# A change to a kernel

A Trainium2 kernel in raw Bass. Each change is traced through the code before it is run; then its result is given, and at the end why.

## The inputs

From the reference program:

~~~python
kernel_name = 'mk_adj_ffn_d2_adj_r2_13e86f'
~~~

The reference program's inputs, by name, type and shape:

~~~text
x: float32 [128, 128, 128]
adj: int32 [128, 128]
L0_gnn_W: float32 [128, 128]
L0_gnn_a: float32 [256, 1]
L0_ffn_gamma: float32 [128]
L0_ffn_beta: float32 [128]
L0_ffn_Wr: float32 [128, 8]
L0_ffn_br: float32 [8]
L0_ffn_W1: float32 [8, 128, 256]
L0_ffn_b1: float32 [8, 256]
L0_ffn_W2: float32 [8, 256, 128]
L0_ffn_b2: float32 [8, 128]
L1_gnn_W: float32 [128, 128]
L1_gnn_a: float32 [256, 1]
L1_ffn_router_w: float32 [32, 128]
L1_ffn_router_b: float32 [32]
L1_ffn_W1: float32 [32, 128, 32]
L1_ffn_b1: float32 [32, 32]
L1_ffn_W2: float32 [32, 32, 128]
L1_ffn_b2: float32 [32, 128]
~~~

## The kernel

This version passes the check below. Parts that the changes do not touch are left out, as marked.

~~~python
from contextlib import ExitStack
import concourse.bass as bass
from concourse import mybir
F32 = mybir.dt.float32
BF16 = mybir.dt.bfloat16
I32 = mybir.dt.int32
U32 = mybir.dt.uint32
ALU = mybir.AluOpType
ACT = mybir.ActivationFunctionType
AX = mybir.AxisListType
P = 128
NGRAPH = 128
G = 4
T = G * P
NG = NGRAPH // G
NTOK = NGRAPH * P
E0, H0 = 8, 256
E1, H1 = 32, 32
EPS = 1e-5
SLOPE = (0.2, 0.01)
MASKED = -(2.0 ** 100)
REGION = NTOK + 2 * P
NB = (E0 * (E0 - 1) // 2, E1)
NTILE = (NTOK // P + NB[0] - 1, NTOK // P + NB[1])
QUADS = NTILE[1] // 4
DUMMY = (NB[0] // 2 * REGION, NB[1] // 2 * REGION)
ROW = 132
WLO, WHI, RS, ID = 128, 129, 130, 131
NOWHERE = 1 << 20
EW = H0 + 2
PW = 2 * EW
VW = H1 + 1 + P
NX, NS, ND = 7, 10, 4
BATCH = ([(0, 2), (2, 2)] + [(4 * b, 4) for b in range(1, NG // 4 - 1)] + [(NG - 4, 2), (NG - 2, 2)],
         [(2 * b, 2) for b in range(NG // 2)])
ORDER = [(l * NG + g, k) for l in range(2) for g, k in BATCH[l]]
OF_GROUP = {g + d: b for b, (g, k) in enumerate(ORDER) for d in range(k)}
LAST = {g + k - 1: b for b, (g, k) in enumerate(ORDER)}
def parts(b):
    g, k = ORDER[b]
    i = g % NG + k - 1 + 6
    if k < 4:
        return i, i, i, i + 1
    return (i, i + 1, i + 2, i + 3) if i < NG - 1 else (i, i + 1, i + 1, i + 2)
PART = [[{parts(b)[p]: b for b in range(len(ORDER)) if ORDER[b][0] // NG == l} for p in range(4)] for l in range(2)]
RB = 4 * G
LOGITS = (T - G * E0, T - G * E1)
def program(nc, x, adj, W_0, a_0, gamma, beta, Wr, br, W1_0, b1_0, W2_0, b2_0,
            W_1, a_1, rw, rb, W1_1, b1_1, W2_1, b2_1, out):
    with ExitStack() as ctx:
        def sb(name, shape, dt=F32):
            return ctx.enter_context(nc.sbuf_tensor(name, shape, dt))
        sems = {}
        def sem(name):
            if name not in sems:
                sems[name] = ctx.enter_context(nc.semaphore(name))
            return sems[name]
        def after(eng, name, n, per=1, k=None):
            if n >= 0:
                eng.wait_ge(sem(name), per * n + (per if k is None else k))
        bank = [ctx.enter_context(nc.psum_tensor(f"bank{i}", [P, T], F32)) for i in range(8)]
        TP, XP, HB, SM = bank[0], bank[1], bank[4], bank[7]
        SB, AB = bank[2:4], bank[5:7]
        xs0 = nc.dram_tensor("xs0", [DUMMY[0] + P, ROW], F32, kind="Internal").ap()
        xs1 = nc.dram_tensor("xs1", [DUMMY[1] + P, ROW], F32, kind="Internal").ap()
        xs = (xs0, xs1)
        x2d = nc.dram_tensor("x2d", [NTOK, P], F32, kind="Internal").ap()
        vpd = nc.dram_tensor("vpd", [E1 * P, VW], F32, kind="Internal").ap()
        wpd = nc.dram_tensor("wpd", [NB[0] * P, PW], F32, kind="Internal").ap()
# ... lines 70 to 74 left out
        below = sb("below", [P, P], BF16)
        sel96 = sb("sel96", [96, P], BF16)
        cmat = sb("cmat", [P, P])
        eps = sb("eps", [P, 2, 2 * G])
        neghalf = sb("neghalf", [P, 2 * G])
        mask = [sb(f"mask{l}", [P, P], BF16) for l in range(2)]
        wraw = [sb(f"wraw{l}", [P, P + 2]) for l in range(2)]
        wcat = [sb(f"wcat{l}", [P, P]) for l in range(2)]
# ... lines 83 to 104 left out
        iota = sb("iota", [P, E1 + 1])
# ... lines 106 to 113 left out
        xb = [sb(f"xb{s}", [P, G, P]) for s in range(NX)]
        xs_ = sb("xs_", [P, G, P])
        xT = sb("xT", [P, T])
        x1T = sb("x1T", [P, T])
        st = {k: sb(f"st{k}", [P, G, 6]) for k in "AC"}
        mv = sb("mv", [P, 2, G, 2])
        ve = sb("ve", [P, 2 * G])
        rstd = [sb(f"rstd{s}", [P, 2 * G]) for s in range(2)]
        hg = [sb(f"hg{s}", [P, T]) for s in range(3)]
        nmax = sb("nmax", [P, G])
        nm = sb("nm", [P, G])
        p1 = sb("p1", [P, G, P])
        p2 = sb("p2", [P, G, P])
        pm = sb("pm", [P, G, P])
        pt = sb("pt", [P, T])
        rsum = sb("rsum", [P, G])
        rinv = [sb(f"rinv{s}", [P, G]) for s in range(3)]
# ... lines 131 to 133 left out
        stag = [sb(f"stag{s}", [P, G, ROW]) for s in range(NS)]
# ... lines 135 to 138 left out
        ma = sb("ma", [P, RB])
        mb = sb("mb", [P, RB])
        k1 = sb("k1", [P, RB])
        k2 = sb("k2", [P, RB])
        sd = sb("sd", [P, RB])
        hd = sb("hd", [P, RB])
        th = sb("th", [P, RB])
        ka = sb("ka", [P, RB])
        kb = sb("kb", [P, RB])
        kc = sb("kc", [P, RB])
        pid = sb("pid", [P, RB])
        oh = sb("oh", [P, RB * NB[0]], BF16)
        base = [sb(f"base{s}", [P, E1]) for s in range(2)]
# ... lines 152 to 176 left out
        with ExitStack() as early:
            def raw(name, shape, dt=F32):
                return early.enter_context(nc.sbuf_tensor(name, shape, dt))
# ... lines 180 to 189 left out
        NXI, NW, NO = 16, 6, 8
        with ExitStack() as first_mixture:
            def fm(name, shape):
                return first_mixture.enter_context(nc.sbuf_tensor(name, shape, F32))
# ... lines 194 to 200 left out
        TX = [bank[0][:, 0:P], bank[1][:, 0:P]]
        HID = [bank[2][:, :].rearrange("p (j s) -> p j s", j=4), bank[3][:, :].rearrange("p (j s) -> p j s", j=4)]
        YB = [bank[4][:, 0:2 * P], bank[5][:, 0:2 * P]]
        NXQ, NOQ, NVQ = 8, 4, 5
# ... lines 205 to 209 left out
        TQ, HQ, YQ = bank[0], bank[1:3], bank[3:5]
        def numbers(engine, ap, top):
            return nc.values_load_multi_w_load_instructions(
                ap, engines=[engine], min_val=0, max_val=top,
                skip_runtime_bounds_check_because="the table is made from counts of rows")[1]
        def column(engine, l, k, t, top):
            n = min(8, NTILE[l] - t)
            return numbers(engine, tab[l][2 * k + t // P:2 * k + t // P + 1, t % P:t % P + n], top)
        def g4(t):
            return t[:, :].rearrange("p (g f) -> p g f", g=G)
# ... lines 220 to 222 left out
            def const(name, dst_, src):
                sp.dma_start(dst_, src).then_inc(sem(name), 16)
            def load(n):
                l, g = divmod(n, NG)
                after(sp, "x1", n - NX)
                sp.dma_start(xb[n % NX][:, :, :], xg[l][g]).then_inc(sem(f"x_in{n % NX}"), 16)
            def fills(l, half):
                sp.wait_ge(sem("fill_row"), l + 1)
                for r in numbers(mybir.EngineType.SP, filli[l][0:1, 16 * half:min(16 * half + 16, NB[l])], DUMMY[l] - P):
                    sp.dma_start(xs[l][bass.ds(r, P), :], pad[:, :]).then_inc(sem(f"filled{l}"), 16)
            def scattered(l):
                for s in range(NS):
                    uses = sum(1 for n in range((l + 1) * NG) if n % NS == s)
                    sp.wait_ge(sem(f"scattered{s}"), 16 * G * uses)
                sp.wait_ge(sem(f"filled{l}"), 16 * (NB[l] + 1))
# ... lines 238 to 314 left out
        def _(pool):
            pool.memset(ident[:, :], 0.0).then_inc(sem("zeroed"), 1)
            pool.wait_ge(sem("zeroed"), 1)
            pool.affine_select(out=ident[:, :], in_=ident[:, :], compare_op=ALU.not_equal, fill=1.0, base=0,
                               pattern=[[-1, P]], channel_multiplier=1).then_inc(sem("ident"), 1)
            pool.memset(neghalf[:, :], -0.5)
            pool.memset(eps[:, :, 0:G], EPS)
            pool.memset(eps[:, 0, G:], EPS * EPS / (1.0 + EPS))
            pool.memset(eps[:, 1, G:], EPS)
            pool.iota(revi[:, :], pattern=[[-1, E1]], base=E1, channel_multiplier=0)
            pool.iota(iotai[:, :], pattern=[[1, E1 + 1]], base=0, channel_multiplier=0)
            pool.iota(tcoli[:, :], pattern=[[P, 2]], base=0, channel_multiplier=1)
            pool.iota(regi[:, :], pattern=[[REGION, E1 // 2]], base=0, channel_multiplier=0).then_inc(sem("iotas"), 1)
            pool.memset(vt[:, :, :], 0.0).then_inc(sem("vt_zero"), 1)
            pool.memset(onesb[:, :], 1.0).then_inc(sem("onesb"), 1)
# ... lines 330 to 332 left out
                               pattern=[[1, P]], channel_multiplier=-1)
            pool.wait_ge(sem("pad"), 1)
            pool.memset(pad[:, ID:ID + 1].bitcast(I32), NOWHERE).then_inc(sem("pad"), 1)
            def spreads(l, i):
                n = l * NG + i
                e = l * (NG + 5) + i
                c = slice(0 if i < NG else G, 2 * G if i >= 5 else G)
                if i < NG:
                    after(pool, "momentsA", n)
                    after(pool, "xn_g", n - 2)
                if i >= 5:
                    after(pool, "momentsC", n - 5)
                    after(pool, "rstdC", n - 6)
                after(pool, "rstd", e - 1)
                pool.tensor_tensor(ve[:, c], mv[:, :, :, :].rearrange("p k g v -> p (k g) v")[:, c, 1],
                                   eps[:, l, c], ALU.add).then_inc(sem("var_eps"), 1)
                after(pool, "var_eps", e)
                pool.tensor_tensor(rstd[e % 2][:, c], ve[:, c], neghalf[:, c], ALU.pow).then_inc(sem("rstd"), 1)
                if i >= 5:
                    m = n - 5
                    s = m % NS
                    if m >= NS:
                        pool.wait_ge(sem(f"scattered{s}"), 16 * G * (m // NS))
                    after(pool, "rstd", e)
                    pool.tensor_copy(stag[s][:, :, RS], rstd[e % 2][:, G:]).then_inc(sem("rstdC"), 1)
                    pool.iota(stag[s][:, :, ID].bitcast(I32), pattern=[[P, G]], base=T * (i - 5),
                              channel_multiplier=1).then_inc(sem("ids"), 1)
            def scatter(n, half):
                l, g = divmod(n, NG)
                s, b = n % NS, OF_GROUP[n]
                after(pool, "dst", b)
                after(pool, "ids", n)
                for q in (2 * half, 2 * half + 1):
                    c = (n - ORDER[b][0]) * G + q
                    pool.indirect_dma_start(out=xs[l], out_offset=bass.IndirectOffsetOnAxis(ap=dst[b % ND][:, c:c + 1], axis=0),
                                            in_=stag[s][:, q, :], in_offset=None).then_inc(sem(f"scattered{s}"), 16)
            def graph_layer(l):
                leave = {}
                step = 0
                for g, k in BATCH[l]:
                    for d in range(k):
                        step = max(step + 1, parts(OF_GROUP[l * NG + g])[3])
                        leave[step] = g + d
                for i in range(max(leave) + 1):
                    if i < NG + 5:
                        spreads(l, i)
                    if i in leave:
                        scatter(l * NG + leave[i], 0)
                        scatter(l * NG + leave[i], 1)
            graph_layer(0)
            for t in range(NTILE[0]):
                after(pool, "ob", t)
# ... lines 385 to 396 left out
        def _(dve):
            links = [0]
            def link(op):
                op.then_inc(sem("link"), 1)
                links[0] += 1
                dve.wait_ge(sem("link"), links[0])
            def stats(k, n, src):
                l, g = divmod(n, NG)
                if k == "A":
                    after(dve, "var_eps", l * (NG + 5) + g - 1)
                elif n:
                    after(dve, "var_eps", l * (NG + 5) + g + 4 if g else NG + 4)
                for q in range(G):
                    last = dve.bn_stats(st[k][:, q, :], src[:, q, 0:P])
                link(last)
                for q in range(G):
                    last = dve.bn_aggr(mv[:, "AC".index(k), q, :], st[k][:, q, :])
                last.then_inc(sem(f"moments{k}"), 1)
# ... lines 415 to 434 left out
            def routing_weights(part):
                if part == 0:
                    dve.wait_ge(sem("route_in"), 16 * 6)
                    link(dve.tensor_scalar(gk[:, :], gcol[:, :], (1.0 + EPS) ** -0.5, None, ALU.mult))
                    dve.tensor_scalar(wrg[:, :], wr_sb[:, :], gk[:, 0:1], None, ALU.mult).then_inc(sem("gk"), 1)
                elif part == 1:
                    dve.wait_ge(sem("rwT_ps"), 1)
                    dve.tensor_copy(rwT[:, :], SM[:, 0:E1]).then_inc(sem("rwT"), 1)
                else:
                    dve.wait_ge(sem("wrc_ps"), 1)
                    dve.tensor_copy(wrc[0][:, :], SM[:, 0:E0])
                    dve.tensor_copy(wrc[1][:, :], SM[:, E0:E0 + E1])
                    dve.tensor_tensor(cl[0][:, :], SM[:, E0 + E1:E0 + E1 + E0], brrow[:, :], ALU.add).then_inc(sem("wrc"), 1)
# ... lines 448 to 453 left out
                dve.wait_ge(sem("iotas"), 1)
# ... lines 455 to 466 left out
            def second_bias(part):
                v = b2s[:, :, 0:P]
                def e8(t, lo, hi):
                    return t[lo:hi, :].rearrange("p (e d) -> p e d", e=E0)
                if part == 0:
                    dve.wait_ge(sem("b2_in"), 16)
                    link(dve.tensor_scalar(b2r[:, :], b2raw[:, :], -1.0, None, ALU.add))
                    link(dve.tensor_copy(b2h[:, :], b2r[:, :]))
                elif part == 1:
                    dve.tensor_copy(v[0:32, :, :], e8(b2h, 0, 32))
                    link(dve.tensor_tensor(b2raw[:, :], b2r[:, :], b2h[:, :], ALU.subtract))
                elif part == 2:
                    link(dve.tensor_copy(b2h[:, :], b2raw[:, :]))
                    dve.tensor_copy(v[32:64, :, :], e8(b2h, 32, 64))
                else:
                    link(dve.tensor_tensor(b2r[:, :], b2raw[:, :], b2h[:, :], ALU.subtract))
                    dve.tensor_copy(v[64:96, :, :], e8(b2r, 64, 96)).then_inc(sem("b2s"), 1)
            def expert_weights(part):
# ... lines 485 to 491 left out
                elif part == 1:
                    dve.wait_ge(sem("b1_ps"), 1)
                    dve.tensor_tensor(b1t[:, :], AB[1][0:E0 * 2, 0:P], b1row[:, :], ALU.add).then_inc(sem("b1t"), 1)
                else:
                    dve.wait_ge(sem("b1_ps"), 2)
                    dve.tensor_copy(w1c[:, :, H0:EW], AB[1][:, P:P + E0 * 2].rearrange("p (e c) -> p e c", e=E0)).then_inc(sem("w1c"), 1)
            def weights(n):
                after(dve, "exps", n)
                after(dve, "pt_ps", n - 1)
                after(dve, "er", n - 3)
                for q in range(G):
                    last = dve.scalar_tensor_tensor(pm[:, q, :], p1[:, q, :], 0.0, p2[:, q, :], ALU.max, ALU.max,
                                                    accum_out=rsum[:, q:q + 1])
                last.then_inc(sem("pm"), 1)
                after(dve, "pm", n)
                dve.reciprocal(rinv[n % 3][:, :], rsum[:, :]).then_inc(sem("rinv"), 1)
            def residual(n):
                l = n // NG
                after(dve, "er", n)
                if n >= NS:
                    dve.wait_ge(sem(f"scattered{n % NS}"), 16 * G * (n // NS))
                to = stag[n % NS][:, :, 0:P]
                if l == 0:
                    link(dve.scalar_tensor_tensor(qq[:, :, :], ee[:, :, :], 1.0, xb[n % NX][:, :, :], ALU.min, ALU.add))
                    dve.tensor_tensor(to, qq[:, :, :], rl[:, :, :], ALU.add).then_inc(sem("x1"), 1)
                else:
                    dve.tensor_tensor(to, xb[n % NX][:, :, :], rl[:, :, :], ALU.add).then_inc(sem("x1"), 1)
            def scores(n):
                l = n // NG
                after(dve, "s_ps", n)
                after(dve, "exps", n - 1)
                link(dve.reduce_max(nmax[:, :], g4(SB[n % 2]), AX.X, negate=True))
                dve.scalar_tensor_tensor(nm[:, :], nmax[:, :], SLOPE[l], nmax[:, :], ALU.mult, ALU.min).then_inc(sem("nm"), 1)
            def ge3(t, k, E):
                return t[:, 0:k * G * E].rearrange("p (g e) -> p g e", e=E)
            def logits(n):
                E = (E0, E1)[n // NG]
                g, k = ORDER[OF_GROUP[n]]
                after(dve, "lg_ps", n)
                after(dve, "rstdC", n)
                o = (n - g) * G
                dve.tensor_tensor(ge3(lgb, k, E)[:, o:o + G, :], SM[:, LOGITS[n // NG]:LOGITS[n // NG] + G * E].rearrange("p (g e) -> p g e", g=G),
                                  stag[n % NS][:, :, RS:RS + 1].broadcast_to([P, G, E]), ALU.mult).then_inc(sem("lg"), 1)
            def wide(c, k, E):
                return c[:, 0:k * G].unsqueeze(2).broadcast_to([P, k * G, E])
            def rows(t, k, E):
                return t[:, 0:E].unsqueeze(1).broadcast_to([P, k * G, E])
            def best(src, k, E, r, m, key):
                a, c = ge3(la, k, E), ge3(lk, k, E)
                link(dve.reduce_max(m[:, 0:k * G], src, AX.X))
                link(dve.tensor_tensor(a, src, wide(m, k, E), ALU.is_ge))
                link(dve.tensor_tensor(c, a, rows(r, k, E), ALU.mult))
                link(dve.reduce_max(key[:, 0:k * G], c, AX.X))
            def first0(b, k):
                E = E0
                L = ge3(lg, k, E)
                link(dve.tensor_tensor(L, ge3(lgb, k, E), rows(cl[0], k, E), ALU.add))
                best(L, k, E, rev[0], ma, k1)
            def second0(b, k):
                E = E0
                L = ge3(lg, k, E)
                link(dve.tensor_tensor(ge3(la, k, E), rows(rev[0], k, E), wide(k1, k, E), ALU.is_equal))
                link(dve.scalar_tensor_tensor(L, ge3(la, k, E), -1e38, L, ALU.mult, ALU.add))
                best(L, k, E, rev[0], mb, k2)
            def pair0(b, k):
                w = k * G
                dve.tensor_tensor(ka[:, 0:w], k1[:, 0:w], k2[:, 0:w], ALU.max)
                dve.tensor_tensor(kb[:, 0:w], k1[:, 0:w], k2[:, 0:w], ALU.min)
                dve.tensor_tensor(sd[:, 0:w], k1[:, 0:w], k2[:, 0:w], ALU.is_gt)
                after(dve, "th", b - 1)
                link(dve.tensor_tensor(hd[:, 0:w], ma[:, 0:w], mb[:, 0:w], ALU.subtract))
                dve.scalar_tensor_tensor(hd[:, 0:w], sd[:, 0:w], 0.5, hd[:, 0:w], ALU.subtract, ALU.mult).then_inc(sem("hd"), 1)
                link(dve.tensor_scalar(kc[:, 0:w], ka[:, 0:w], -0.5, 1.5, ALU.mult, ALU.add))
                link(dve.tensor_tensor(kc[:, 0:w], kc[:, 0:w], ka[:, 0:w], ALU.mult))
                link(dve.scalar_tensor_tensor(pid[:, 0:w], kc[:, 0:w], NB[0] - 1.0, kb[:, 0:w], ALU.add, ALU.subtract))
                after(dve, "rank_ps", b - 1)
                dve.tensor_tensor(ge3(oh, k, NB[0]), rows(iota, k, NB[0]), wide(pid, k, NB[0]), ALU.is_equal).then_inc(sem("oh"), 1)
            def route1(b, k):
                E = E1
                link(dve.tensor_tensor(ge3(lg, k, E), ge3(lgb, k, E), rows(cl[1], k, E), ALU.add))
                best(ge3(lg, k, E), k, E, rev[1], ma, k1)
                after(dve, "rank_ps", b - 1)
                dve.tensor_tensor(ge3(oh, k, E), rows(rev[1], k, E), wide(k1, k, E), ALU.is_equal).then_inc(sem("oh"), 1)
            def places(b):
                g, k = ORDER[b]
                l, w = g // NG, k * G
                B = NB[l]
                after(dve, "rank_ps", b)
                r = SM[:, 0:(w + 1) * B].rearrange("p (g e) -> p g e", e=B)
                old, new = base[b % 2], base[(b + 1) % 2]
                dve.tensor_tensor(new[:, 0:B], old[:, 0:B], r[:, w, :], ALU.add).then_inc(sem("base"), 1)
                dve.tensor_tensor(ge3(pos, k, B), r[:, 0:w, :], old[:, 0:B].unsqueeze(1).broadcast_to([P, w, B]),
                                  ALU.add).then_inc(sem("ranks_read"), 1)
                if l == 0:
                    after(dve, "th", b)
                    for h in range(k):
                        s = (g + h) % NS
                        t = th[:, h * G:(h + 1) * G]
                        dve.tensor_scalar(stag[s][:, :, WLO], t, 0.5, 0.5, ALU.mult, ALU.add)
                        dve.tensor_scalar(stag[s][:, :, WHI], t, -0.5, 0.5, ALU.mult, ALU.add)
                after(dve, "ranks_read", b)
                link(dve.tensor_tensor(ge3(posoh, k, B), ge3(pos, k, B), ge3(oh, k, B), ALU.mult))
                if b >= ND:
                    for m in range(ORDER[b - ND][0], sum(ORDER[b - ND])):
                        dve.wait_ge(sem(f"scattered{m % NS}"), 16 * G * (m // NS + 1))
                with nc.allow_low_precision(reason="row numbers are whole and below 2**24"):
                    dve.reduce_sum(dst[b % ND][:, 0:w], ge3(posoh, k, B), AX.X,
                                   apply_absolute_value=True).then_inc(sem("dst"), 1)
                after(dve, "base", b)
            def tile_table(l):
                B = NB[l]
# ... lines 603 to 651 left out
            def graph_layer(l):
                at = 0 if l == 0 else len(BATCH[0])
                for i in range(NG + 8):
                    n = l * NG + i
                    if l == 0 and 1 <= i <= 4:
                        if i <= 3:
                            routing_weights(i - 1)
                            expert_weights(i - 1)
                        if i == 1:
                            tables()
                    if i == 1:
                        dve.tensor_copy(base[at % 2][:, 0:NB[l]],
                                        first[l][:, :, :].rearrange("p a b -> p (a b)")).then_inc(sem("base0"), 1)
                        after(dve, "base0", l)
                    if 0 < n and i < NG:
                        dve.wait_ge(sem(f"x_in{n % NX}"), 16 * (n // NX + 1))
                        stats("A", n, xb[n % NX])
                    if l == 0 and 1 <= i <= 4:
                        second_bias(i - 1)
                    if i in PART[l][3]:
                        places(PART[l][3][i])
                    if 0 <= i - 6 < NG:
                        logits(n - 6)
                        if n - 6 in LAST:
                            after(dve, "lg", n - 6)
                    if l == 0:
                        for p, part in enumerate((first0, second0, pair0)):
                            if i in PART[0][p]:
                                b = PART[0][p][i]
                                part(b, ORDER[b][1])
                    elif i in PART[1][0]:
                        b = PART[1][0][i]
                        route1(b, ORDER[b][1])
                    if 0 <= i - 1 < NG:
                        scores(n - 1)
                    if 0 <= i - 2 < NG:
                        weights(n - 2)
                    if 0 <= i - 4 < NG:
                        residual(n - 4)
                        after(dve, "x1", n - 4)
                        stats("C", n - 4, stag[(n - 4) % NS])
                tile_table(l)
            graph_layer(0)
            def scaled(t):
                dve.wait_ge(sem(f"xi_in{t % NXI}"), 16 * (t // NXI + 1))
                after(dve, "xn_ps", t - 2)
                dve.tensor_scalar(xn[t % 2][:, :], xi[t % NXI][:, 0:P], xi[t % NXI][:, RS:RS + 1], None,
                                  ALU.mult).then_inc(sem("xn"), 1)
# ... lines 700 to 719 left out
            for i in range(QUADS + 2):
# ... lines 721 to 727 left out
                if j >= 0:
# ... lines 729 to 731 left out
                    dve.scalar_tensor_tensor(oq[j % NOQ][:, :, :], YQ[j % 2][:, :].rearrange("p (g f) -> p g f", g=G), 0.0, xq[j % NXQ][:, :, 0:P], ALU.max,
                                             ALU.add).then_inc(sem("oq"), 1)
        @block.scalar
        def _(act):
            act.wait_ge(sem("ident"), 1)
            act.activation(identb[:, :], ident[:, :], ACT.Copy).then_inc(sem("identb"), 1)
            def spare(k):
                after(act, "spare_ps", k)
                if k < 4:
                    act.activation(w1c[:, 2 * k:2 * k + 2, 0:H0], HB[:, :].rearrange("p (e h) -> p e h", e=2),
                                   ACT.Copy).then_inc(sem("spare"), 1)
                else:
                    act.wait_ge(sem("v2_in"), 16 * 3)
                    act.activation(vt[:, (k - 4) * 16:(k - 3) * 16, 0:H1], HB[:, :].rearrange("p (e h) -> p e h", e=16),
                                   ACT.Copy).then_inc(sem("spare"), 1)
            def graph_layer(l):
                for i in range(NG + 8):
                    n = l * NG + i
                    if l == 0 and 3 <= i < 9:
                        spare(i - 3)
                    if 0 <= i - 1 < NG:
                        after(act, "tx_ps", n - 1)
                        after(act, "s_ps", n - 2)
                        act.activation(xT[:, :], TP[:, :], ACT.Copy).then_inc(sem("xT"), 1)
                    if l == 0 and i - 1 in PART[0][2]:
                        b = PART[0][2][i - 1]
                        after(act, "hd", b)
                        act.activation(th[:, 0:ORDER[b][1] * G], hd[:, 0:ORDER[b][1] * G], ACT.Tanh).then_inc(sem("th"), 1)
                    if 0 <= i - 2 < NG:
                        m = n - 2
                        after(act, "nm", m)
                        after(act, "pm", m - 1)
                        S = g4(SB[m % 2])
                        for q in range(G):
                            act.activation(p1[:, q, :], S[:, q, :], ACT.Exp, bias=nm[:, q:q + 1])
                            last = act.activation(p2[:, q, :], S[:, q, :], ACT.Exp, bias=nm[:, q:q + 1], scale=SLOPE[l])
                        last.then_inc(sem("exps"), 1)
                    if 0 <= i - 4 < NG:
                        m = n - 4
                        after(act, "att_ps", m)
                        after(act, "rinv", m)
                        after(act, "x1", m - 1)
                        for q in range(G):
                            z = AB[m % 2][:, q * P:(q + 1) * P]
                            if l == 0:
                                act.activation(ee[:, q, :], z, ACT.Exp, scale=rinv[m % 3][:, q:q + 1])
                            last = act.activation(rl[:, q, :], z, ACT.Relu, scale=rinv[m % 3][:, q:q + 1])
                        last.then_inc(sem("er"), 1)
                    if 0 <= i - 5 < NG:
                        after(act, "x1_ps", n - 5)
                        after(act, "lg_ps", n - 6)
                        act.activation(x1T[:, :], XP[:, :], ACT.Copy).then_inc(sem("x1T"), 1)
                    if i < NG:
                        act.wait_ge(sem(f"x_in{n % NX}"), 16 * (n // NX + 1))
                        after(act, "rstd", l * (NG + 5) + i)
                        after(act, "tx_ps", n - 1)
                        for q in range(G):
                            last = act.activation(xs_[:, q, :], xb[n % NX][:, q, :], ACT.Copy, scale=rstd[(l * (NG + 5) + i) % 2][:, q:q + 1])
                        last.then_inc(sem("xn_g"), 1)
                    if 0 <= i - 1 < NG:
                        m = n - 1
                        after(act, "h_ps", m)
                        after(act, "att_ps", m - 3)
                        act.activation(hg[m % 3][:, :], HB[:, :], ACT.Copy).then_inc(sem("hg"), 1)
                    if 0 <= i - 2 < NG:
                        after(act, "pt_ps", n - 2)
                        after(act, "att_ps", n - 3)
                        act.activation(pt[:, :], XP[:, :], ACT.Copy).then_inc(sem("pt"), 1)
            def fills(l):
                act.wait_ge(sem("fill_row"), l + 1)
                for r in numbers(mybir.EngineType.Activation, filli[l][0:1, 16:NB[l]], DUMMY[l] - P):
                    act.dma_start(xs[l][bass.ds(r, P), :], pad[:, :]).then_inc(sem(f"filled{l}"), 16)
# ... lines 804 to 809 left out
                    c = (j // 2) * EW + H0 + j % 2
                    last = act.activation(hT[t % 2][:, j, :], HID[t % 2][:, j, :], ACT.Gelu, bias=wt[t % NW][:, c:c + 1])
                last.then_inc(sem("gelu"), 1)
            graph_layer(1)
            fills(1)
            for i in range(QUADS + 1):
                j = i
# ... lines 817 to 829 left out
        def _(pe):
# ... lines 831 to 836 left out
            def routing_weights(part):
                if part == 0:
                    pe.wait_ge(sem("route_in"), 16 * 6)
                    pe.transpose(SM[:, 0:E1], rw_row[:, :], ident[0:E1, 0:E1]).then_inc(sem("rwT_ps"), 1)
                    return
                pe.wait_ge(sem("gk"), 1)
                pe.wait_ge(sem("rwT"), 1)
                pe.matmul(SM[:, 0:E0], cmat[:, :], wrg[:, :], start=True, stop=False, skip_group_check=True)
                pe.matmul(SM[:, E0:E0 + E1], cmat[:, :], rwT[:, :], start=False, stop=False, skip_group_check=True)
                pe.matmul(SM[:, E0 + E1:E0 + E1 + E0], bcol[:, 0:1].broadcast_to([P, P]), wr_sb[:, :], start=False, stop=True,
                          skip_group_check=True).then_inc(sem("wrc_ps"), 1)
            def first_bias(part):
                if part == 0:
                    pe.wait_ge(sem("w1_in"), 16 * 2)
                    pe.wait_ge(sem("bdiag"), 1)
                    for k in range(E0 * 2):
                        last = pe.matmul(AB[1][0:E0 * 2, 0:P], bdiag[:, k, :], w1raw[:, k * P:(k + 1) * P], start=(k == 0),
                                         stop=(k == E0 * 2 - 1))
                    last.then_inc(sem("b1_ps"), 1)
                else:
                    pe.wait_ge(sem("b1t"), 1)
                    pe.transpose(AB[1][:, P:P + E0 * 2], b1t[:, :], ident[0:E0 * 2, 0:E0 * 2]).then_inc(sem("b1_ps"), 1)
            def spare(k):
                if k < 4:
                    pe.wait_ge(sem("w1g"), 1)
                    pe.matmul(HB[:, :], cmat[:, :], w1g[:, k * T:(k + 1) * T], start=True, stop=True).then_inc(sem("spare_ps"), 1)
                else:
                    pe.wait_ge(sem("v_in"), 16)
                    pe.matmul(HB[:, :], cmat[:, :], v1raw[:, (k - 4) * T:(k - 3) * T], start=True,
                              stop=True).then_inc(sem("spare_ps"), 1)
            def turn(to, src, done):
                for q in range(G):
                    last = pe.transpose(to[:, q * P:(q + 1) * P], src[:, q, 0:P], ident[:, :])
                last.then_inc(sem(done), 1)
            def graph_layer(l):
                E = (E0, E1)[l]
                B = NB[l]
                for i in range(NG + 8):
                    n = l * NG + i
                    if 0 <= i - 1 < NG:
# ... lines 877 to 886 left out
                            last = pe.matmul(HB[:, c], xT[:, c], wcat[l][:, :], start=(q == 0), stop=(q == G - 1),
                                             skip_group_check=True)
                        last.then_inc(sem("h_ps"), 1)
                        after(pe, "exps", m - 2)
                        S = SB[m % 2]
                        pe.matmul(g4(S), identb[:, :], mask[l][:, :].unsqueeze(1).broadcast_to([P, G, P]), start=True,
                                  stop=False, skip_group_check=True)
# ... lines 894 to 897 left out
                                  skip_group_check=True).then_inc(sem("s_ps"), 1)
# ... lines 899 to 934 left out
                                             start=False, stop=(q == w - 1), skip_group_check=True)
                        last.then_inc(sem("rank_ps"), 1)
                    if 0 <= i - 2 < NG:
                        after(pe, "pm", n - 2)
                        after(pe, "x1T", min(n - 5, l * NG + NG - 1) if i >= 5 else l * NG - 1)
                        turn(XP, pm, "pt_ps")
                    if i < NG:
                        after(pe, "xn_g", n)
                        after(pe, "xT", n - 1)
# ... lines 944 to 1016 left out
_INS = ["x", "adj", "L0_gnn_W", "L0_gnn_a", "L0_ffn_gamma", "L0_ffn_beta", "L0_ffn_Wr", "L0_ffn_br", "L0_ffn_W1",
        "L0_ffn_b1", "L0_ffn_W2", "L0_ffn_b2", "L1_gnn_W", "L1_gnn_a", "L1_ffn_router_w", "L1_ffn_router_b",
        "L1_ffn_W1", "L1_ffn_b1", "L1_ffn_W2", "L1_ffn_b2"]
def kernel(**inputs):
# ... lines 1021 to 1025 left out
    for name in _INS:
        a = np.ascontiguousarray(inputs[name])
        arrays[f"in_{name}"] = a
        args.append(nc.dram_tensor(f"in_{name}", a.shape, mybir.dt.from_np(a.dtype), kind="ExternalInput").ap())
    o = nc.dram_tensor("out", [NGRAPH, P, P], F32, kind="ExternalOutput").ap()
# ... lines 1031 to 1034 left out
~~~

## The check

Each version is built for the chip and then run in the instruction-level simulator with its race detector on. The run must end, and the outputs must be finite and agree with the reference within bounds. A version can fail by a data race, a semaphore race, a deadlock, NaN or inf, wrong values, a read of memory that it has not written, or a refusal by the build. The simulator fills memory that was never written with NaN and refuses most reads of bytes that still belong to an earlier tile. The race detector takes semaphore waits and drains, with what follows from them, as order. Queue order serves between TensorE's matmuls and transposes, except in the row-tile case below; on another engine it does not order a compute instruction's write after an earlier compute instruction's read, whatever the distance. It also counts as data races, when nothing orders them, two engines on one PSUM bank and 32-partition quadrant, reads included; two matmuls from different row tiles of one tiling mode into one bank and quadrant; and two Pool instructions in which different Q7 cores both read or both write the same 16 partitions, the cores being counted from each operand's start partition. A wait on an engine's compute instruction covers its earlier compute instructions. Most reads of SBUF or PSUM bytes last written under another tensor's name are refused, padding included.

## Change 1, to the kernel above

~~~diff
--- before.py
+++ after.py
@@ -75,8 +75,7 @@
         below = sb("below", [P, P], BF16)
         sel96 = sb("sel96", [96, P], BF16)
         cmat = sb("cmat", [P, P])
-        eps = sb("eps", [P, 2, 2 * G])
-        neghalf = sb("neghalf", [P, 2 * G])
+        eps = sb("eps", [P, 2])
         mask = [sb(f"mask{l}", [P, P], BF16) for l in range(2)]
         wraw = [sb(f"wraw{l}", [P, P + 2]) for l in range(2)]
         wcat = [sb(f"wcat{l}", [P, P]) for l in range(2)]
@@ -117,14 +116,13 @@
         x1T = sb("x1T", [P, T])
         st = {k: sb(f"st{k}", [P, G, 6]) for k in "AC"}
         mv = sb("mv", [P, 2, G, 2])
-        ve = sb("ve", [P, 2 * G])
-        rstd = [sb(f"rstd{s}", [P, 2 * G]) for s in range(2)]
+        lv = sb("lv", [P, 2, G])
+        rstd = [sb(f"rstd{s}", [P, G]) for s in range(2)]
         hg = [sb(f"hg{s}", [P, T]) for s in range(3)]
-        nmax = sb("nmax", [P, G])
         nm = sb("nm", [P, G])
-        p1 = sb("p1", [P, G, P])
-        p2 = sb("p2", [P, G, P])
-        pm = sb("pm", [P, G, P])
+        sc = sb("sc", [P, G, P])
+        lr = sb("lr", [P, G, P])
+        pw = sb("pw", [P, G, P])
         pt = sb("pt", [P, T])
         rsum = sb("rsum", [P, G])
         rinv = [sb(f"rinv{s}", [P, G]) for s in range(3)]
@@ -142,7 +140,9 @@
         k2 = sb("k2", [P, RB])
         sd = sb("sd", [P, RB])
         hd = sb("hd", [P, RB])
-        th = sb("th", [P, RB])
+        eg = sb("eg", [P, RB])
+        ga = sb("ga", [P, RB])
+        gb = sb("gb", [P, RB])
         ka = sb("ka", [P, RB])
         kb = sb("kb", [P, RB])
         kc = sb("kc", [P, RB])
@@ -317,10 +317,8 @@
             pool.wait_ge(sem("zeroed"), 1)
             pool.affine_select(out=ident[:, :], in_=ident[:, :], compare_op=ALU.not_equal, fill=1.0, base=0,
                                pattern=[[-1, P]], channel_multiplier=1).then_inc(sem("ident"), 1)
-            pool.memset(neghalf[:, :], -0.5)
-            pool.memset(eps[:, :, 0:G], EPS)
-            pool.memset(eps[:, 0, G:], EPS * EPS / (1.0 + EPS))
-            pool.memset(eps[:, 1, G:], EPS)
+            pool.memset(eps[:, 0:1], EPS)
+            pool.memset(eps[:, 1:2], EPS * EPS / (1.0 + EPS))
             pool.iota(revi[:, :], pattern=[[-1, E1]], base=E1, channel_multiplier=0)
             pool.iota(iotai[:, :], pattern=[[1, E1 + 1]], base=0, channel_multiplier=0)
             pool.iota(tcoli[:, :], pattern=[[P, 2]], base=0, channel_multiplier=1)
@@ -333,35 +331,23 @@
                                pattern=[[1, P]], channel_multiplier=-1)
             pool.wait_ge(sem("pad"), 1)
             pool.memset(pad[:, ID:ID + 1].bitcast(I32), NOWHERE).then_inc(sem("pad"), 1)
-            def spreads(l, i):
-                n = l * NG + i
-                e = l * (NG + 5) + i
-                c = slice(0 if i < NG else G, 2 * G if i >= 5 else G)
-                if i < NG:
-                    after(pool, "momentsA", n)
-                    after(pool, "xn_g", n - 2)
-                if i >= 5:
-                    after(pool, "momentsC", n - 5)
-                    after(pool, "rstdC", n - 6)
-                after(pool, "rstd", e - 1)
-                pool.tensor_tensor(ve[:, c], mv[:, :, :, :].rearrange("p k g v -> p (k g) v")[:, c, 1],
-                                   eps[:, l, c], ALU.add).then_inc(sem("var_eps"), 1)
-                after(pool, "var_eps", e)
-                pool.tensor_tensor(rstd[e % 2][:, c], ve[:, c], neghalf[:, c], ALU.pow).then_inc(sem("rstd"), 1)
-                if i >= 5:
-                    m = n - 5
-                    s = m % NS
-                    if m >= NS:
-                        pool.wait_ge(sem(f"scattered{s}"), 16 * G * (m // NS))
-                    after(pool, "rstd", e)
-                    pool.tensor_copy(stag[s][:, :, RS], rstd[e % 2][:, G:]).then_inc(sem("rstdC"), 1)
-                    pool.iota(stag[s][:, :, ID].bitcast(I32), pattern=[[P, G]], base=T * (i - 5),
-                              channel_multiplier=1).then_inc(sem("ids"), 1)
+            def scaled(n):
+                pool.wait_ge(sem(f"x_in{n % NX}"), 16 * (n // NX + 1))
+                after(pool, "rstdA", n)
+                after(pool, "tx_ps", n - 1)
+                pool.tensor_tensor(xs_[:, :, :], xb[n % NX][:, :, :], rstd[n % 2][:, :].unsqueeze(2).broadcast_to([P, G, P]),
+                                   ALU.mult).then_inc(sem("xn_g"), 1)
+            def identities(n):
+                if n >= NS:
+                    pool.wait_ge(sem(f"scattered{n % NS}"), 16 * G * (n // NS))
+                pool.iota(stag[n % NS][:, :, ID].bitcast(I32), pattern=[[P, G]], base=T * (n % NG),
+                          channel_multiplier=1).then_inc(sem("ids"), 1)
             def scatter(n, half):
                 l, g = divmod(n, NG)
                 s, b = n % NS, OF_GROUP[n]
                 after(pool, "dst", b)
                 after(pool, "ids", n)
+                after(pool, "rstdC", n)
                 for q in (2 * half, 2 * half + 1):
                     c = (n - ORDER[b][0]) * G + q
                     pool.indirect_dma_start(out=xs[l], out_offset=bass.IndirectOffsetOnAxis(ap=dst[b % ND][:, c:c + 1], axis=0),
@@ -374,10 +360,13 @@
                         step = max(step + 1, parts(OF_GROUP[l * NG + g])[3])
                         leave[step] = g + d
                 for i in range(max(leave) + 1):
-                    if i < NG + 5:
-                        spreads(l, i)
+                    if 5 <= i < NG + 5:
+                        identities(l * NG + i - 5)
                     if i in leave:
                         scatter(l * NG + leave[i], 0)
+                    if i < NG:
+                        scaled(l * NG + i)
+                    if i in leave:
                         scatter(l * NG + leave[i], 1)
             graph_layer(0)
             for t in range(NTILE[0]):
@@ -402,10 +391,7 @@
                 dve.wait_ge(sem("link"), links[0])
             def stats(k, n, src):
                 l, g = divmod(n, NG)
-                if k == "A":
-                    after(dve, "var_eps", l * (NG + 5) + g - 1)
-                elif n:
-                    after(dve, "var_eps", l * (NG + 5) + g + 4 if g else NG + 4)
+                after(dve, f"log{k}", n - 1)
                 for q in range(G):
                     last = dve.bn_stats(st[k][:, q, :], src[:, q, 0:P])
                 link(last)
@@ -495,15 +481,9 @@
                 else:
                     dve.wait_ge(sem("b1_ps"), 2)
                     dve.tensor_copy(w1c[:, :, H0:EW], AB[1][:, P:P + E0 * 2].rearrange("p (e c) -> p e c", e=E0)).then_inc(sem("w1c"), 1)
-            def weights(n):
+            def inverse_sums(n):
                 after(dve, "exps", n)
-                after(dve, "pt_ps", n - 1)
                 after(dve, "er", n - 3)
-                for q in range(G):
-                    last = dve.scalar_tensor_tensor(pm[:, q, :], p1[:, q, :], 0.0, p2[:, q, :], ALU.max, ALU.max,
-                                                    accum_out=rsum[:, q:q + 1])
-                last.then_inc(sem("pm"), 1)
-                after(dve, "pm", n)
                 dve.reciprocal(rinv[n % 3][:, :], rsum[:, :]).then_inc(sem("rinv"), 1)
             def residual(n):
                 l = n // NG
@@ -517,11 +497,10 @@
                 else:
                     dve.tensor_tensor(to, xb[n % NX][:, :, :], rl[:, :, :], ALU.add).then_inc(sem("x1"), 1)
             def scores(n):
-                l = n // NG
-                after(dve, "s_ps", n)
+                after(dve, "s_copy", n)
                 after(dve, "exps", n - 1)
-                link(dve.reduce_max(nmax[:, :], g4(SB[n % 2]), AX.X, negate=True))
-                dve.scalar_tensor_tensor(nm[:, :], nmax[:, :], SLOPE[l], nmax[:, :], ALU.mult, ALU.min).then_inc(sem("nm"), 1)
+                link(dve.scalar_tensor_tensor(lr[:, :, :], g4(SB[n % 2]), SLOPE[n // NG], sc[:, :, :], ALU.mult, ALU.max))
+                dve.reduce_max(nm[:, :], lr[:, :, :], AX.X, negate=True).then_inc(sem("nm"), 1)
             def ge3(t, k, E):
                 return t[:, 0:k * G * E].rearrange("p (g e) -> p g e", e=E)
             def logits(n):
@@ -558,9 +537,8 @@
                 dve.tensor_tensor(ka[:, 0:w], k1[:, 0:w], k2[:, 0:w], ALU.max)
                 dve.tensor_tensor(kb[:, 0:w], k1[:, 0:w], k2[:, 0:w], ALU.min)
                 dve.tensor_tensor(sd[:, 0:w], k1[:, 0:w], k2[:, 0:w], ALU.is_gt)
-                after(dve, "th", b - 1)
-                link(dve.tensor_tensor(hd[:, 0:w], ma[:, 0:w], mb[:, 0:w], ALU.subtract))
-                dve.scalar_tensor_tensor(hd[:, 0:w], sd[:, 0:w], 0.5, hd[:, 0:w], ALU.subtract, ALU.mult).then_inc(sem("hd"), 1)
+                after(dve, "eg", b - 1)
+                dve.tensor_tensor(hd[:, 0:w], mb[:, 0:w], ma[:, 0:w], ALU.subtract).then_inc(sem("hd"), 1)
                 link(dve.tensor_scalar(kc[:, 0:w], ka[:, 0:w], -0.5, 1.5, ALU.mult, ALU.add))
                 link(dve.tensor_tensor(kc[:, 0:w], kc[:, 0:w], ka[:, 0:w], ALU.mult))
                 link(dve.scalar_tensor_tensor(pid[:, 0:w], kc[:, 0:w], NB[0] - 1.0, kb[:, 0:w], ALU.add, ALU.subtract))
@@ -583,12 +561,16 @@
                 dve.tensor_tensor(ge3(pos, k, B), r[:, 0:w, :], old[:, 0:B].unsqueeze(1).broadcast_to([P, w, B]),
                                   ALU.add).then_inc(sem("ranks_read"), 1)
                 if l == 0:
-                    after(dve, "th", b)
+                    after(dve, "eg", b)
+                    link(dve.tensor_scalar(ga[:, 0:w], eg[:, 0:w], 1.0, None, ALU.add))
+                    link(dve.reciprocal(gb[:, 0:w], ga[:, 0:w]))
+                    link(dve.scalar_tensor_tensor(ga[:, 0:w], eg[:, 0:w], 1.0, gb[:, 0:w], ALU.subtract, ALU.mult))
+                    link(dve.scalar_tensor_tensor(gb[:, 0:w], sd[:, 0:w], 0.5, ga[:, 0:w], ALU.subtract, ALU.mult))
                     for h in range(k):
                         s = (g + h) % NS
-                        t = th[:, h * G:(h + 1) * G]
-                        dve.tensor_scalar(stag[s][:, :, WLO], t, 0.5, 0.5, ALU.mult, ALU.add)
-                        dve.tensor_scalar(stag[s][:, :, WHI], t, -0.5, 0.5, ALU.mult, ALU.add)
+                        t = gb[:, h * G:(h + 1) * G]
+                        dve.tensor_scalar(stag[s][:, :, WLO], t, -1.0, 0.5, ALU.mult, ALU.add)
+                        dve.tensor_scalar(stag[s][:, :, WHI], t, 0.5, None, ALU.add)
                 after(dve, "ranks_read", b)
                 link(dve.tensor_tensor(ge3(posoh, k, B), ge3(pos, k, B), ge3(oh, k, B), ALU.mult))
                 if b >= ND:
@@ -653,6 +635,9 @@
                 at = 0 if l == 0 else len(BATCH[0])
                 for i in range(NG + 8):
                     n = l * NG + i
+                    if 0 < n and i < NG:
+                        dve.wait_ge(sem(f"x_in{n % NX}"), 16 * (n // NX + 1))
+                        stats("A", n, xb[n % NX])
                     if l == 0 and 1 <= i <= 4:
                         if i <= 3:
                             routing_weights(i - 1)
@@ -663,9 +648,6 @@
                         dve.tensor_copy(base[at % 2][:, 0:NB[l]],
                                         first[l][:, :, :].rearrange("p a b -> p (a b)")).then_inc(sem("base0"), 1)
                         after(dve, "base0", l)
-                    if 0 < n and i < NG:
-                        dve.wait_ge(sem(f"x_in{n % NX}"), 16 * (n // NX + 1))
-                        stats("A", n, xb[n % NX])
                     if l == 0 and 1 <= i <= 4:
                         second_bias(i - 1)
                     if i in PART[l][3]:
@@ -682,10 +664,10 @@
                     elif i in PART[1][0]:
                         b = PART[1][0][i]
                         route1(b, ORDER[b][1])
+                    if 0 <= i - 2 < NG:
+                        inverse_sums(n - 2)
                     if 0 <= i - 1 < NG:
                         scores(n - 1)
-                    if 0 <= i - 2 < NG:
-                        weights(n - 2)
                     if 0 <= i - 4 < NG:
                         residual(n - 4)
                         after(dve, "x1", n - 4)
@@ -733,6 +715,7 @@
                                              ALU.add).then_inc(sem("oq"), 1)
         @block.scalar
         def _(act):
+            act.preload_act_table_set("natural_log_exp_and_others")
             act.wait_ge(sem("ident"), 1)
             act.activation(identb[:, :], ident[:, :], ACT.Copy).then_inc(sem("identb"), 1)
             def spare(k):
@@ -756,16 +739,36 @@
                     if l == 0 and i - 1 in PART[0][2]:
                         b = PART[0][2][i - 1]
                         after(act, "hd", b)
-                        act.activation(th[:, 0:ORDER[b][1] * G], hd[:, 0:ORDER[b][1] * G], ACT.Tanh).then_inc(sem("th"), 1)
+                        act.activation(eg[:, 0:ORDER[b][1] * G], hd[:, 0:ORDER[b][1] * G], ACT.Exp).then_inc(sem("eg"), 1)
                     if 0 <= i - 2 < NG:
                         m = n - 2
                         after(act, "nm", m)
-                        after(act, "pm", m - 1)
-                        S = g4(SB[m % 2])
+                        after(act, "pt_ps", m - 1)
+                        after(act, "rinv", m - 1)
                         for q in range(G):
-                            act.activation(p1[:, q, :], S[:, q, :], ACT.Exp, bias=nm[:, q:q + 1])
-                            last = act.activation(p2[:, q, :], S[:, q, :], ACT.Exp, bias=nm[:, q:q + 1], scale=SLOPE[l])
+                            last = act.activation(pw[:, q, :], lr[:, q, :], ACT.Exp, bias=nm[:, q:q + 1], accum_out=rsum[:, q:q + 1])
                         last.then_inc(sem("exps"), 1)
+                    if i < NG:
+                        after(act, "momentsA", n)
+                        if n == 0:
+                            act.wait_ge(sem("iotas"), 1)
+                        after(act, "rstdA", n - 1)
+                        act.activation(lv[:, 0, :], mv[:, 0, :, 1], ACT.Ln, bias=eps[:, 0:1]).then_inc(sem("logA"), 1)
+                    if 0 <= i - 5 < NG:
+                        after(act, "momentsC", n - 5)
+                        after(act, "rstdC", n - 6)
+                        act.activation(lv[:, 1, :], mv[:, 1, :, 1], ACT.Ln, bias=eps[:, 1 - l:2 - l]).then_inc(sem("logC"), 1)
+                    if i < NG:
+                        after(act, "logA", n)
+                        after(act, "xn_g", n - 2)
+                        act.activation(rstd[n % 2][:, :], lv[:, 0, :], ACT.Exp, scale=-0.5).then_inc(sem("rstdA"), 1)
+                    if 0 <= i - 5 < NG:
+                        after(act, "logC", n - 5)
+                        act.activation(stag[(n - 5) % NS][:, :, RS], lv[:, 1, :], ACT.Exp, scale=-0.5).then_inc(sem("rstdC"), 1)
+                    if 0 <= i - 1 < NG:
+                        after(act, "s_ps", n - 1)
+                        after(act, "nm", n - 2)
+                        act.activation(sc[:, :, :], g4(SB[(n - 1) % 2]), ACT.Copy).then_inc(sem("s_copy"), 1)
                     if 0 <= i - 4 < NG:
                         m = n - 4
                         after(act, "att_ps", m)
@@ -781,13 +784,6 @@
                         after(act, "x1_ps", n - 5)
                         after(act, "lg_ps", n - 6)
                         act.activation(x1T[:, :], XP[:, :], ACT.Copy).then_inc(sem("x1T"), 1)
-                    if i < NG:
-                        act.wait_ge(sem(f"x_in{n % NX}"), 16 * (n // NX + 1))
-                        after(act, "rstd", l * (NG + 5) + i)
-                        after(act, "tx_ps", n - 1)
-                        for q in range(G):
-                            last = act.activation(xs_[:, q, :], xb[n % NX][:, q, :], ACT.Copy, scale=rstd[(l * (NG + 5) + i) % 2][:, q:q + 1])
-                        last.then_inc(sem("xn_g"), 1)
                     if 0 <= i - 1 < NG:
                         m = n - 1
                         after(act, "h_ps", m)
@@ -810,6 +806,7 @@
                     c = (j // 2) * EW + H0 + j % 2
                     last = act.activation(hT[t % 2][:, j, :], HID[t % 2][:, j, :], ACT.Gelu, bias=wt[t % NW][:, c:c + 1])
                 last.then_inc(sem("gelu"), 1)
+            act.preload_act_table_set("natural_log_exp_and_others")
             graph_layer(1)
             fills(1)
             for i in range(QUADS + 1):
@@ -887,7 +884,7 @@
                             last = pe.matmul(HB[:, c], xT[:, c], wcat[l][:, :], start=(q == 0), stop=(q == G - 1),
                                              skip_group_check=True)
                         last.then_inc(sem("h_ps"), 1)
-                        after(pe, "exps", m - 2)
+                        after(pe, "nm", m - 2)
                         S = SB[m % 2]
                         pe.matmul(g4(S), identb[:, :], mask[l][:, :].unsqueeze(1).broadcast_to([P, G, P]), start=True,
                                   stop=False, skip_group_check=True)
@@ -935,9 +932,9 @@
                                              start=False, stop=(q == w - 1), skip_group_check=True)
                         last.then_inc(sem("rank_ps"), 1)
                     if 0 <= i - 2 < NG:
-                        after(pe, "pm", n - 2)
+                        after(pe, "exps", n - 2)
                         after(pe, "x1T", min(n - 5, l * NG + NG - 1) if i >= 5 else l * NG - 1)
-                        turn(XP, pm, "pt_ps")
+                        turn(XP, pw, "pt_ps")
                     if i < NG:
                         after(pe, "xn_g", n)
                         after(pe, "xT", n - 1)
~~~

### Trace

1. Hunks in order.
- Buffers: `eps` becomes [P,2]; `neghalf`, `ve`, `nmax`, `p1`, `p2`, `pm`, `th` go; `lv`, `sc`, `lr`, `pw`, `eg`, `ga`, `gb` come; `rstd` halves.
- Pool: eps memsets; `spreads` becomes `scaled` (writes `xs_`) and `identities`; `scatter` gains a `rstdC` wait and its halves surround `scaled`.
- DVE: `stats` waits on `logA`/`logC`; `weights` becomes `inverse_sums`; `scores` is rebuilt; the pair weights use `eg`, `ga`, `gb`; stats A moves up.
- Act: table preloads, `eg`, new `exps`, `logA`/`logC`, `rstdA`/`rstdC`, `s_copy`; the `xs_` block goes.
- PE: `SB` reuse waits on `nm`; the turn reads `pw` after `exps`.

2. Space. Bytes per partition: `eps` 64 to 8, `neghalf` -32, `ve` 32 to `lv` 32, `rstd` -32, `nmax` -16, three 2048-byte tiles for three, `th` 64 to 192. The raw sum falls by 8.

3. eps. Column 0 is EPS, column 1 EPS*EPS/(1+EPS). A takes `eps[:, 0:1]`; C takes `eps[:, 1 - l:2 - l]`, column 1 at l=0 and 0 at l=1. These match the old tables. Is the read ordered after the memsets? Act at n=0 waits for `iotas`, a later Pool instruction whose wait covers them. Removed `neghalf` and `th` have no remaining printed reader.

4. A statistics chain. At n=0, `after(dve,"logA",-1)` is skipped; the stats A call for n=0 is left out. At n=5, DVE waits `logA` at 5 before overwriting `st` and `mv[:,0]`; that Ln waited for `momentsA` 4. Act's Ln 5 waits `rstdA` 5, so Exp 4 has read `lv[:,0]`. Exp 5 writes `rstd[1]` after `xn_g` reaches 4, so Pool trip 3 is done with it. Counts run continuously, 32 per layer, and n=32 waits `logA` 32. The C chain has the same form through `logC` and `rstdC`.

5. `stag` RS. Does Act write it while an old scatter or logits reads it? Act's Ln needs `momentsC` for the same graph; DVE's `residual(n)` first waited `scattered` at 16*G*(n//NS), and logits for n-10 came earlier on DVE. The Exp's `logC` wait follows that. `scatter` now waits `rstdC` itself, and `identities` keeps the `scattered` wait for ID.

6. `scaled` on Pool. Operands are SBUF float32 with a stride-0 broadcast, no PSUM. It waits `x_in`, `rstdA` and `tx_ps` n-1, the last guarding `xs_`. Can SP reload `xb` under the read? Load n+7 waits `x1` n, which follows `er`, `att_ps`, `hg`, `h_ps`, `xT`, `tx_ps`, then `xn_g` n. The PE waits `xn_g` before its turn. The parts of that chain in omitted PE lines are not claimed individually; the `tx_ps` link and the data flow from `xT` carry it. The next `x_in` increment therefore also follows Pool's wait.

7. Scores and softmax. Act copies `SB[(n-1)%2]` to `sc` after `s_ps` and `nm` n-2. DVE waits `s_copy`, so the two engines never share that bank unordered; only one of its inputs is PSUM, as the Trainium skill's PSUM page demands of VectorE. lr = max(SLOPE*S, S), and nm = -max(lr), linked. The old value exp(max of S-m and SLOPE*S-m) is exp(lr-m), identical mathematically; masked entries near -2^100 times the slope still give 0 in a row that has an unmasked entry. `lr` and `nm` are rewritten only after `exps` n-1. PE reuses the bank after `nm` m-2, which follows both the copy and the DVE read.

8. `pw` and `rsum`. Act waits `pt_ps` m-1 and `rinv` m-1, covering the PE read and the reciprocal. PE waits `exps`; `rinv` is written after `exps` and `er` n-3. Accumulator output is legal on this engine; the ScalarE tables page describes it as adding results along the free dimension. Each of the four calls has its own `rsum` column, and the value replaces the old fused sum.

9. Pair weights. eg = exp(mb-ma); ga = 1+eg, gb = 1/ga, ga = (eg-1)/(1+eg) = -tanh(d/2), gb = -(sd-0.5)tanh(d/2). WLO = 0.5-gb and WHI = 0.5+gb, equal to the old pair, since old th was 2(sd-0.5)tanh(d/2). No overflow: eg is at most 1.

10. Does `sd` live long enough? It is now read in `places(b)`. Pair/places trips: b=0 7/8, b=1 9/10, b=2 15/16, b=3 19/20, b=6 31/32, b=7 34/35, b=8 35/36, b=9 37/38. The tight case is trip 35: places(7) precedes pair0(8) in the body, and the read of `sd` is linked. `ga` and `gb` are linked at each step. `eg` b+1 needs `hd` b+1, issued after places(b). `hd` is rewritten after `eg` b-1.

11. Deadlock, trip i. Act runs xT n-1, eg, exps n-2, Ln A n, Ln C n-5, rstd's, s_copy n-1, er n-4, x1T n-5, hg n-1, pt n-2. DVE supplies `nm` n-2, `rinv` n-3, `momentsC` n-5 and `hd` in trip i-1, and `momentsA` n at the top of trip i, needing `logA` n-1 from Act's trip i-1. DVE then uses `exps` n-2, `s_copy` n-1, `er` n-4 and `logC` n-5 in Act's order. PE's S matmul needs `nm` n-3. Its remaining matmuls (894-897) are left out; the `s_ps` wait before rewriting `xT` fits their reading `xT`, and HB holds no score columns. If they needed `hg` n-1, `s_copy` would block, but nothing printed says so.

12. Pool holding `scaled(i)` behind a scatter: does `dst` need xs_ of the same trip? Places runs at or before `leave`'s step: steps 8, 9, 10, 11, 16 to 19, and on to 40 to 43. Trip 16's places(2) needs `rank_ps` 2 and `eg` 2 (Act trip 16, before Ln A), neither needing `xn_g` 16. PE's rank block precedes its tx turn. `identities(n)` at trip n+5 needs slot n-10, scattered by trip n+2. `rstdA` n waits for `logA` n and `xn_g` n-2, not for `xn_g` n. No cycle appears.

13. Accuracy and tables. Exp and Ln share `natural_log_exp_and_others` by the ScalarE page, with Relu and Copy as fillers; Gelu between layers is followed by a second preload. The Trainium skill does not say how the preload call is checked. exp(-0.5 ln v) carries a small relative error, common to one token's logits before the bias, so route flips look improbable.

14. Weighing. No certain fault is found. The riskiest new access is DVE's read of `SB` beside Act's copy, closed by `after(dve, "s_copy", n)` and PE's `nm` m-2. `sd`'s longer life closes at trip 35. Residual risk lies in omitted PE order and the preload call. The forecast is a pass.

Verdict before the run: it passes the check (chance of passing: 85 in 100).

### Result

The version failed with a data race.

~~~text
RaceCondition: Single-core race (core 0)
READ(ka) without proper synchronization with prior op WRITE(ka) which is DVE instruction #193, but this READ is only synchronized with DVE instructions through #192.
Prior Instruction I-8349 : DVE TensorTensor wait:S[link]>=44 out=[dt.float32@ka_set:[[16, 128], [1, 8]]] in=[dt.float32@k1_set:[[16, 128], [1, 8]], dt.float32@k2_set:[[16, 128], [1, 8]]] op=AluOpType.max 
Current Instruction I-8353 : DVE TensorScalarPtr out=[dt.float32@kc_set:[[16, 128], [1, 8]]] in=[dt.float32@ka_set:[[16, 128], [1, 8]], -0.5, 1.5] op0=AluOpType.mult reverse0=False op1=AluOpType.add reverse1=False apply_transpose=False is_tensor_scalar_addr=False is_scalar_tensor_tensor=False is_tensor_tensor_scan=False negate_second_output=False  update:S[link]++1
~~~

## Trying a fix

The READ(ka) belongs to the current instruction I-8353, the first `kc` operation in `pair0`; the unordered write is DVE instruction #193, I-8349, the maximum of `k1` and `k2`. Its width of 8 is `k * G` for a batch of two graphs. The read is synchronized only through #192, and the `link` wait at 44 stands on the write, so it lies before it. After `ka`, `kb` and `sd`, the old code linked the subtraction into `hd`, and that wait covered all three writes. The change removed this `link` and left only the `hd` increment, which DVE never waits for; `eg` b-1 covers only the previous batch. A repair must supply a DVE wait or an explicit drain between the `ka` write and `kc`. Waiting on `hd` b covers `ka`, `kb` and `sd` and uses an increment already there. The other new producer-reader pairs in `scores` and `places` are linked.

~~~diff
--- before.py
+++ after.py
@@ -540,4 +540,5 @@
                 after(dve, "eg", b - 1)
                 dve.tensor_tensor(hd[:, 0:w], mb[:, 0:w], ma[:, 0:w], ALU.subtract).then_inc(sem("hd"), 1)
+                after(dve, "hd", b)
                 link(dve.tensor_scalar(kc[:, 0:w], ka[:, 0:w], -0.5, 1.5, ALU.mult, ALU.add))
                 link(dve.tensor_tensor(kc[:, 0:w], kc[:, 0:w], ka[:, 0:w], ALU.mult))
~~~

Batch b makes the increment that brings `hd` to b+1, and DVE now waits for that count before `kc`. The wait covers the earlier writes of `ka`, `kb` and `sd`. It depends only on an instruction already issued by DVE, so it adds no cycle, and it takes no space and alters no count. The remaining risk is a second fault hidden by the early stop, in left-out lines that leaned on removed waits, or in numerical agreement. Chance of passing: 83 in 100.

The patched version passed the check.

The run confirms that a DVE wait between the `ka` write and `kc` removes the reported race and that no further fault shows in this check; the patched version was not run on a chip. The patch cures the fault and keeps all of change 1. It gives up starting `kc` before the `hd` subtraction ends, an overlap that the kernel before the change did not have either. A `link` on the `sd` comparison would serve too.

## Why change 1 failed

The deciding rule is the checker's: queue order on DVE is not order, while waits and drains are. Before change 1, the wait inside `link(dve.tensor_tensor(hd[:, 0:w], ma[:, 0:w], mb[:, 0:w], ALU.subtract))` protected these lines.

Harm on a chip is unclear: the Trainium skill's VectorE page says a same-engine read after write is not made safe by the drain, yet in its measured cases one intervening operation removed the staleness, and here three intervene.

The trace in hindsight. Step 9 missed the fault. It checked the algebra of the new weights, rightly, but never recorded that the hunk in `pair0` drops a `link`; step 1 also passed over that loss, mentioning only `eg`, `ga` and `gb` for the pair weights. Step 10 followed `sd` and `hd`, not `ka`.

It was assumed that `pair0` kept its order after the edit. The wait inside `link(dve.tensor_scalar(kc[:, 0:w], ka[:, 0:w], -0.5, 1.5, ALU.mult, ALU.add))` comes after the read, so it could not stand in for the lost one.

`kb` and `sd` stayed covered even in the failing version, since their readers come after the later links. Step 10's trips and its finding on `sd` recount correctly, as does the 8-byte fall in step 2. Step 11's words "in Act's order" are inexact, without harm: Act issues `logC` n-5 before `s_copy` n-1 and `er` n-4, and DVE waits for it after them. Step 14's "No certain fault is found" was false.

To carry over. When an edit drops a wait on DVE, even where it leaves a signal for another engine, list every earlier DVE write and read that the lost wait covered. For each later access that conflicts with one of them, find another wait or drain that orders the two.
